# A change to a kernel

A Trainium2 kernel in Tile. Each change is traced through the code before it is run; then its result is given, and at the end why.

## The inputs

From the reference program:

~~~python
kernel_name = 'mk_conv_attn_hybrid_d2_conv_nchw384_2a8d00'
~~~

The reference program's inputs, by name, type and shape:

~~~text
x: float32 [8, 384, 32, 32]
L0_conv_qkv_w: float32 [384, 1152]
L0_conv_qkv_b: float32 [1152]
L0_conv_proj_w: float32 [384, 384]
L0_conv_proj_b: float32 [384]
L0_conv_mlp_w1: float32 [2, 192]
L0_conv_mlp_b1: float32 [192]
L0_conv_mlp_w2: float32 [192, 8]
L0_conv_mlp_b2: float32 [8]
L1_attn_qkv_w: float32 [1152, 384]
L1_attn_proj_w: float32 [384, 384]
L1_attn_proj_b: float32 [384]
L1_ffn_W1: float32 [1536, 384]
L1_ffn_b1: float32 [1536]
L1_ffn_W2: float32 [384, 1536]
L1_ffn_b2: float32 [384]
~~~

## The kernel

This version passes the check below. Parts that the changes do not touch are left out, as marked.

~~~python
from contextlib import ExitStack
import concourse.bass as bass
import concourse.tile as tile
from concourse import bass_isa, mybir
from concourse._compat import with_exitstack
from concourse.bass import ts
from concourse.masks import make_identity
F32 = mybir.dt.float32
F32R = mybir.dt.float32r
AF = mybir.ActivationFunctionType
ALU = mybir.AluOpType
AX = mybir.AxisListType
PSUM = bass.MemoryType.PSUM
DRAM = bass.MemoryType.DRAM
P = 128
QP = P // 2
B, C, IH, IW = 8, 384, 32, 32
N = IH * IW
KC = C // P
MT = N // P
HALF = 512
NH = N // HALF
H0, D0 = 8, 48
S0 = 64
NP0 = H0 // 2
NF0 = NP0 - 1
FR = D0 // NF0
HID = 192
HC = HID // 2
RW = 2 * IW - 1
NREL = RW * RW
QROWS = P // IW
GW = 2 * IH - QROWS
GROUPS = 32
H1, D1 = 6, 64
NP1 = H1 // 2
FF = 4 * C
FC = FF // P
NG = 5
# ... lines 40 to 43 left out
class _Later:
    def __init__(self):
        self.due = []
    def after(self, steps, work):
        self.due.append([steps, work])
    def step(self):
        for d in self.due:
            d[0] -= 1
        ready = [d for d in self.due if d[0] <= 0]
        self.due = [d for d in self.due if d[0] > 0]
        for d in ready:
# ... lines 55 to 58 left out
def _pipeline(units, first, second):
    held = []
    for u in units:
        held.append((u, first(u)))
        if len(held) > LAG:
            second(*held.pop(0))
    for h in held:
        second(*h)
class _Shared:
    def __init__(self, tc, ctx):
        nc = tc.nc
        self.pool = ctx.enter_context(tc.tile_pool(name="s_pool", bufs=1))
        self.ps = ctx.enter_context(tc.tile_pool(name="s_ps", bufs=4, space=PSUM))
        self.rsqrt = self.pool.tile([P, 1], F32, tag="rsqrt", name="rsqrt")
        nc.gpsimd.memset(self.rsqrt, -0.5)
        self.ones = self.pool.tile([P, P], F32, tag="ones", name="ones")
        nc.gpsimd.memset(self.ones, 1.0)
    def mm2(self, name):
        return self.ps.tile([P, NH, HALF], F32, tag="p", name=name)
    def image(self, name):
# ... lines 79 to 135 stand in the diff
    kept = keep.enter_context(tc.tile_pool(name="a_kept", bufs=1, side="right"))
    with ExitStack() as ctx:
        const = ctx.enter_context(tc.tile_pool(name="a_const", bufs=1))
        qkp = ctx.enter_context(tc.tile_pool(name="a_qk", bufs=NP0))
        ep = ctx.enter_context(tc.tile_pool(name="a_e", bufs=9))
        small = ctx.enter_context(tc.tile_pool(name="a_small", bufs=2))
        dram = keep.enter_context(tc.tile_pool(name="a_dram", bufs=2, space=DRAM))
        mm2 = shared.mm2
        rsqrt = shared.rsqrt
        def etile(name, shape=(P, N)):
            return ep.tile(list(shape), F32, tag="e", name=name)
        def flat2(t):
            return t.rearrange("p h q -> p (h q)")
        later = _Later()
        over = kept.tile([P, 1], F32, tag="over", name="over")
        nc.gpsimd.memset(over, -1.0)
        SP = S0 - D0
        v = const.tile([P, MT, H0, S0], F32, tag="v", name="v")
        nc.gpsimd.memset(v, 1.0)
        def backwards(last, *dims):
            dims = [(1, n) if isinstance(n, int) else n for n in dims]
            return bass.AP(last.tensor, last.offset, [last.ap[0]] + [[-s, n] for s, n in dims])
        QT, QN = 32, 2 * HALF
        rel = etile("rel")
        w1 = const.tile([P, HID], F32, tag="w1", name="w1")
        b1 = const.tile([HC, 2], F32, tag="b1", name="b1")
        w2 = const.tile([HC, 2, QT], F32, tag="w2", name="w2")
        b2 = const.tile([P, 1], F32, tag="b2", name="b2")
        nc.vector.memset(rel, 0.0)
        nc.vector.memset(w2, 0.0)
        nc.vector.memset(b2, 0.0)
        for g in range(P // QT):
            at = g * QN
# ... lines 169 to 181 stand in the diff
            for k in range(KC):
                nc.sync.dma_start(t[:, k], x[b, ts(k, P)].rearrange("p h w -> p (h w)"))
            return t
        first = load(0)
        grow = const.tile([P, H0, GW, IW], F32, tag="grow", name="grow")
        assert FR == S0 - D0
        both = shared.weights("w0")
        wqk = both[:, 0 : KC * 2 * C].rearrange(
            "p (k s h d) -> p k s h d", k=KC, s=2, d=S0
        )
        wv = both[:, KC * 2 * C :].rearrange("p (k c) -> p k c", k=KC)
        bqk = const.tile([P, 2, NF0], F32, tag="bqk", name="bqk")
        bv = const.tile([P, C], F32, tag="bv", name="bv")
        wp = kept.tile([P, NF0, C], F32, tag="wp", name="wp")
        wl = kept.tile([P, C], F32, tag="wl", name="wl")
        bp = kept.tile([P, KC], F32, tag="bp", name="bp")
        nc.gpsimd.memset(wl, 0.0)
        qkv_w, qkv_b = ins["L0_conv_qkv_w"], ins["L0_conv_qkv_b"]
        raw = grow.rearrange("p h w x -> p (h w x)")[:, 0 : KC * 2 * C].rearrange(
            "p (k s c) -> p k s c", k=KC, s=2
        )
        nc.sync.dma_start(
# ... lines 204 to 209 stand in the diff
                nc.vector.tensor_copy(
                    wqk[:, :, s, :, 0:D0],
                    raw[:, :, s, 0:whole].rearrange("p k (h d) -> p k h d", d=D0),
                )
                for j in range(2):
                    at = whole + j * D0
                    nc.vector.tensor_copy(
                        wqk[:, :, s, j::2, D0:S0],
                        raw[:, :, s, at : at + D0].rearrange("p k (c d) -> p k c d", d=FR),
                    )
        def load_bias_qk():
            with nc.allow_non_contiguous_dma(reason="a bias, once"):
                for j in range(2):
                    for row, n, at, step in (
                        (j * S0, D0, j * D0, 2 * D0),
# ... lines 225 to 239 stand in the diff
                for row, n, at, step in (
# ... lines 241 to 255 stand in the diff
            hids = {}
            for k in range(2):
                for a in range(2):
                    ph = mm2(f"ph{r}{k}{a}")
                    for i in range(2):
                        g = 2 * a + i
                        nc.tensor.matmul(
                            ph[0:HC, i], w1[g * QT : g * QT + 2, ts(k, HC)],
                            rel[g * QT : g * QT + 2, ts(r, HALF)], start=True, stop=True,
                        )
                    hid = etile(f"hid{r}{k}{a}", (HC, 2, HALF))
                    nc.scalar.activation(
                        hid.rearrange("p i q -> p (i q)"), ph[0:HC].rearrange("p i q -> p (i q)"),
                        AF.Gelu, bias=b1[:, k : k + 1],
                    )
                    hids[k, a] = hid
            return hids
        tiny = const.tile([P, 2], F32, tag="tiny", name="tiny")
        nc.gpsimd.memset(tiny, 0.0)
        def table_part(r, hids):
            pb = mm2(f"pb{r}")
            for k in range(2):
                for g in range(P // QT):
                    nc.tensor.matmul(
                        pb[ts(g, QT), 0], w2[:, k, :], hids[k, g // 2][:, g % 2],
                        start=(k == 0), stop=(k == 1),
                    )
            part = etile(f"part{r}", (P, HALF))
            nc.vector.tensor_scalar_add(backwards(part[:, HALF - 1 : HALF], HALF), pb[:, 0], b2)
            for g in range(P // QT):
                at = g * QN + r * HALF
                n = min(HALF, NREL - at)
                nc.sync.dma_start(
                    table[:, NREL - at - n : NREL - at],
                    part[g * QT : g * QT + H0, HALF - n : HALF],
                )
        def grow_load(h, c, staged):
            run = (WR - 1) * RW + IW
            wide = oT[:, staged, 0 : WR * RW] if staged else etile(f"wide{h}_{c}", (P, WR * RW))
            for dy in range(QROWS):
                src = table[h : h + 1, :]
                at = src.offset + NREL - 1 - (WR * (c + 1) + QROWS - 2 - dy) * RW - 2 * (IW - 1)
                nc.sync.dma_start(
                    wide[ts(dy, IW), 0:run], bass.AP(src.tensor, at, [[1, IW], [1, run]])
                )
            return wide
        def grow_turn(h, c, wide):
            last = (WR - 1) * RW + IW - 1
            turned = backwards(wide[:, last : last + 1], (RW, WR), IW)
            if c % 2 == 0:
                nc.scalar.copy(grow[:, h, ts(c, WR), :], turned)
            else:
                nc.vector.tensor_copy(grow[:, h, ts(c, WR), :], turned)
        def group_norm(b, xn):
            stats = small.tile([P, KC, NH, 6], F32, tag="gst", name=f"gst{b}")
            there = dram.tile([C, NH * 6], F32, tag="there", name=f"there{b}")
            back = dram.tile([C, 2], F32, tag="back", name=f"back{b}")
# ... lines 313 to 319 left out
            def gather():
                with nc.allow_non_contiguous_dma(reason="statistics"):
# ... lines 322 to 329 left out
            def scatter():
# ... lines 331 to 336 left out
                nc.gpsimd.tensor_copy(of, mv.unsqueeze(1).to_broadcast([GROUPS, C // GROUPS, 2]))
                with nc.allow_non_contiguous_dma(reason="statistics"):
# ... lines 339 to 351 left out
        def project_qk(b, xn):
            qk = {
                pair: qkp.tile([P, 2, N], F32, tag="qk", name=f"qk{b}_{pair}") for pair in range(NP0)
            }
            for pair in range(NF0):
                t = qk[pair]
                for s in range(2):
                    pq = mm2(f"pq{b}_{pair}_{s}")
# ... lines 360 to 369 left out
                    bias = bqk[:, s, pair : pair + 1]
                    if s == 0:
                        nc.vector.tensor_scalar(
                            t[:, s], flat2(pq), bias, D0**-0.5, ALU.add, ALU.mult
                        )
                    else:
                        nc.scalar.activation(t[:, s], flat2(pq), AF.Identity, bias=bias)
                    later.step()
                for j in range(2):
                    nc.sync.dma_start(
                        qk[NF0][j * S0 + pair * FR : j * S0 + (pair + 1) * FR],
                        t[j * S0 + D0 : (j + 1) * S0],
                    )
            return qk
        def project_v(b, xn):
            for m2 in range(MT // 2):
                pv = mm2(f"pv{b}_{m2}")
                for i in range(2):
                    for k in range(KC):
                        nc.tensor.matmul(
                            pv[:, i, 0:C], xn[:, k, ts(2 * m2 + i, P)], wv[:, k, :],
                            start=(k == 0), stop=(k == KC - 1),
                        )
                for i in range(2):
                    nc.vector.tensor_add(
                        v[:, 2 * m2 + i, :, SP:S0],
                        pv[:, i, 0:C].rearrange("p (h d) -> p h d", d=D0),
                        bv.rearrange("p (h d) -> p h d", d=D0),
                    )
                later.step()
        acc = {}
        def scores(b, qk, u, weigh):
            pair, h, m2 = u
            s = [mm2(f"s{b}_{pair}_{h}_{m2}_{j}") for j in range(2)]
            for i in range(2):
                for c in range(2):
                    for j in range(2):
                        rows = slice(j * S0, j * S0 + D0)
# ... lines 408 to 412 left out
            w0 = GW - IH - QROWS * 2 * m2 + h * IH // NH
            es = []
            for j in range(2):
                e = etile(f"e{b}_{pair}_{h}_{m2}_{j}")
                near = grow[:, 2 * pair + j, w0, 0:1]
                nc.vector.tensor_add(
                    e.rearrange("p (i q) -> p i q", i=2), s[j],
                    bass.AP(near.tensor, near.offset, [near.ap[0], [-QROWS * IW, 2], [1, HALF]]),
                )
                nc.scalar.activation(e, e, AF.Exp)
                es.append(e)
# ... lines 424 to 426 left out
        def weigh(b, u, es):
            pair, h, m2 = u
            if m2 == 0:
                acc[b, pair] = mm2(f"o{b}_{pair}_{h}")
            po = acc[b, pair]
            for i in range(2):
                for r in range(2):
                    keys = ts(r, QP)
                    for j in range(2):
                        nc.tensor.matmul(
                            po[ts(j, S0), r], v[keys, 2 * m2 + i, 2 * pair + j, :],
# ... lines 438 to 449 left out
        def divide(b, pair):
            o = oT[:, pair]
            sd = dram.tile([2, N], F32, tag="sd", name=f"sd{b}_{pair}")
            rd = dram.tile([2, N], F32, tag="rd", name=f"rd{b}_{pair}")
            mine = sums[:, b, pair]
            inv = kept.tile([P, 2 * N // P], F32, tag="inv", name=f"inv{b}_{pair}", bufs=2)
            for j in range(2):
                nc.sync.dma_start(sd[j : j + 1], oT[j * S0 : j * S0 + 1, pair])
            with nc.allow_non_contiguous_dma(reason="sums"):
                nc.sync.dma_start(mine, sd.rearrange("j (p c) -> (j p) c", c=2 * N // P))
                nc.gpsimd.tensor_tensor(inv, mine, over.to_broadcast([P, 2 * N // P]), ALU.pow)
                nc.sync.dma_start(rd.rearrange("j (p c) -> (j p) c", c=2 * N // P), inv)
            rb = []
            def spread():
                rb.append(kept.tile([P, N], F32, tag="rb", name=f"rb{b}_{pair}"))
                for j in range(2):
                    nc.sync.dma_start(rb[0][ts(j, S0)], rd[j].partition_broadcast(S0))
                later.after(2, multiply)
            def multiply():
                nc.gpsimd.tensor_mul(o, o, rb[0])
                if b == B - 1:
                    if pair < NF0:
                        for j in range(2):
                            nc.gpsimd.memset(oT[j * S0 : j * S0 + SP, pair], 0.0)
                elif pair == NF0:
                    for c in range(NF0):
                        for j in range(2):
                            row = j * S0 + SP + c * FR
                            nc.sync.dma_start(
                                oT[j * S0 : j * S0 + SP, c], oT[row : row + FR, pair]
                            )
            later.after(2 if pair == NF0 else 3, spread)
        pps = {}
        def products(b, m, pairs):
            if (b, m) not in pps:
                pps[b, m] = mm2(f"pp{b}_{m}")
            for k in pairs:
                for h in range(NH):
                    nc.tensor.matmul(
                        pps[b, m][:, h], (wp[:, k] if k < NF0 else wl)[:, ts(m, P)],
                        oT[:, k, ts(h, HALF)],
                        start=(k == 0), stop=(k == (NF0 if b == B - 1 else NF0 - 1)),
                    )
        def residuals(b, temp):
            res = []
            for m in range(KC):
                res.append(temp(f"res{b}_{m}"))
                nc.sync.dma_start(res[m], x[b, ts(m, P)].rearrange("p h w -> p (h w)"))
            return res
        def project_out(b, res, pairs):
            for m in range(KC):
                products(b, m, pairs)
                nc.vector.scalar_tensor_tensor(
                    res[m], flat2(pps[b, m]), bp[:, m : m + 1], res[m], ALU.add, ALU.add
                )
                nc.sync.dma_start(x1[b][ts(m, P), :], res[m])
        units = [
# ... lines 507 to 523 stand in the diff
            for _ in range(n):
                part = parts.pop(0)
                waiting.append((*part, grow_load(*part, staged)))
        def grow_turns(n):
# ... lines 528 to 541 stand in the diff
                done = held.pop(0) if len(held) == LAG else None
                held.append(
                    (u, scores(b, qk, u, lambda: weigh(b, *done) if done else None))
                )
                if i == (8 if b == 0 else 1) and b + 1 < B:
                    xn = load(b + 1)
                    for at, stage in zip((5, 6, 7, 10, 13), group_norm(b + 1, xn)):
                        later.after(at, stage)
# ... lines 550 to 556 stand in the diff
            if b + 1 < B:
                qk = project_qk(b + 1, xn)
            for done in held:
                finish = weigh(b, *done)
                if finish is not None:
                    finish()
            if b + 1 < B:
                project_v(b + 1, xn)
        for m in range(KC):
            products(B - 1, m, range(NF0))
        later.finish()
    def load_rest(temp):
        rest.extend(residuals(B - 1, temp))
    def finish():
        project_out(B - 1, rest, range(NF0, NP0))
        keep.close()
    rest = []
    return load_rest, finish
def _range_check(tc, sums, flag, temp):
    nc = tc.nc
    every = sums.rearrange("p b n c -> p (b n c)")
    good, bad = [], []
    def over():
        good.append(temp("good"))
# ... lines 581 to 583 left out
    def worst():
        nc.vector.tensor_scalar(good[0], good[0], -1.0, 1.0, ALU.mult, ALU.add)
        bad.extend((temp("bad"), temp("worst")))
# ... lines 587 to 594 left out
def _layer0_shifted(tc, ins, x1):
    nc = tc.nc
    x = ins["x"]
    with ExitStack() as ctx:
        const = ctx.enter_context(tc.tile_pool(name="g_const", bufs=1))
# ... lines 600 to 604 left out
        nc.sync.dma_start(gmat, ins["gmat"].rearrange("(k p) c -> p k c", p=P))
        wqk = const.tile([P, KC, 2, H0, S0], F32, tag="wqk", name="wqk")
        wv = const.tile([P, KC, C], F32, tag="wv", name="wv")
        bqk = const.tile([P, 2, NP0], F32, tag="bqk", name="bqk")
        bv = const.tile([P, C], F32, tag="bv", name="bv")
        wp = const.tile([P, NP0, C], F32, tag="wp", name="wp")
        bp = const.tile([P, KC], F32, tag="bp", name="bp")
# ... lines 612 to 614 left out
        qkv_w, qkv_b = ins["L0_conv_qkv_w"], ins["L0_conv_qkv_b"]
        for k in range(KC):
            for s in range(2):
                nc.sync.dma_start(
                    wqk[:, k, s, :, 0:D0],
                    qkv_w[ts(k, P), ts(s, C)].rearrange("p (h d) -> p h d", d=D0),
                )
        nc.sync.dma_start(wv, qkv_w[:, 2 * C : 3 * C].rearrange("(k p) c -> p k c", p=P))
        nc.sync.dma_start(bv, qkv_b[2 * C : 3 * C].partition_broadcast(P))
        for h in range(H0):
            rows = slice((h % 2) * S0, (h % 2) * S0 + D0)
            for s in range(2):
                at = s * C + h * D0
                nc.sync.dma_start(bqk[rows, s, h // 2 : h // 2 + 1], qkv_b[at : at + D0].unsqueeze(1))
            nc.sync.dma_start(wp[rows, h // 2, :], ins["L0_conv_proj_w"][ts(h, D0), :])
        with nc.allow_non_contiguous_dma(reason="a bias, once"):
            nc.sync.dma_start(bp, ins["L0_conv_proj_b"].rearrange("(k p) -> p k", p=P))
        grow = const.tile([P, H0, GW, IW], F32, tag="grow", name="grow")
        _relative_bias(tc, ins, grow)
        xp = ctx.enter_context(tc.tile_pool(name="g_x", bufs=1))
        one = ctx.enter_context(tc.tile_pool(name="g_one", bufs=1))
        two = ctx.enter_context(tc.tile_pool(name="g_two", bufs=2))
        sp = ctx.enter_context(tc.tile_pool(name="g_s", bufs=4))
        small = ctx.enter_context(tc.tile_pool(name="g_small", bufs=4))
        ps_s = ctx.enter_context(tc.tile_pool(name="g_ps_s", bufs=2, space=PSUM))
        ps_t = ctx.enter_context(tc.tile_pool(name="g_ps_t", bufs=2, space=PSUM))
        ps_m = ctx.enter_context(tc.tile_pool(name="g_ps_m", bufs=2, space=PSUM))
        v = one.tile([P, MT, H0, S0], F32, tag="v", name="v")
# ... lines 643 to 645 left out
        def load(b):
            t = xp.tile([P, KC, N], F32, tag="x", name="x")
            nc.sync.dma_start(t, x[bass.ds(b, 1)].rearrange("o (k p) h w -> p (o k) (h w)", p=P))
            return t
        def group_norm(b, xt, xn):
# ... lines 651 to 656 left out
            pm = mm(f"gm")
            for m in range(KC):
                for k in range(KC):
                    nc.tensor.matmul(
                        pm[:, m : m + 1], gmat[:, k, ts(m, P)], mv[:, k, 0:1],
# ... lines 662 to 664 left out
            nc.vector.tensor_copy(gmean, pm[:, 0:KC])
# ... lines 666 to 677 left out
            nc.scalar.activation(rstd, pv[:, 0:KC], AF.Sqrt, bias=gn_eps)
            nc.vector.reciprocal(rstd, rstd)
            for k in range(KC):
                nc.vector.tensor_scalar(
                    xn[:, k, :], xt[:, k, :], gmean[:, k : k + 1], rstd[:, k : k + 1],
                    ALU.subtract, ALU.mult,
                )
        def project_v(b, xn):
            for mt in range(MT):
                pv = mm(f"pv{mt}")
                for k in range(KC):
                    nc.tensor.matmul(
                        pv[:, 0:C], xn[:, k, ts(mt, P)], wv[:, k, :],
                        start=(k == 0), stop=(k == KC - 1),
                    )
                nc.vector.tensor_add(
                    v[:, mt, :, 0:D0],
                    pv[:, 0:C].rearrange("p (h d) -> p h d", d=D0),
                    bv.rearrange("p (h d) -> p h d", d=D0),
                )
        def project_qk(b, pair, xn):
            qk = two.tile([P, 2, N], F32, tag="qk", name=f"qk{pair}")
            for s in range(2):
                for h in range(NH):
# ... lines 702 to 709 left out
                    bias = bqk[:, s, pair : pair + 1]
                    if s == 0:
                        nc.vector.tensor_scalar(
                            qk[:, s, ts(h, HALF)], pq, bias, D0**-0.5, ALU.add, ALU.mult
                        )
                    else:
                        nc.scalar.activation(qk[:, s, ts(h, HALF)], pq, AF.Identity, bias=bias)
            return qk
        def batch(b, xt):
            xn = one.tile([P, KC, N], F32, tag="xn", name=f"xn")
            group_norm(b, xt, xn)
            project_v(b, xn)
            oT = one.tile([P, NP0, N], F32, tag="oT", name=f"oT")
            qks, pts = {}, {}
            def scores(u):
# ... lines 725 to 730 left out
                rows = slice(j * S0, j * S0 + D0)
                s = ps_s.tile([P, N], F32, tag="s", name="s" + name)
# ... lines 733 to 737 left out
                e = sp.tile([P, N], F32, tag="e", name="e" + name)
                mx = small.tile([P, 1], F32, tag="mx", name="mx" + name)
                w0 = GW - IH - QROWS * t
                nc.vector.tensor_tensor_reduce(
                    out=e, in0=s, in1=grow[:, h, w0 : w0 + IH, :].rearrange("p w c -> p (w c)"),
                    scale=1.0, scalar=-3.4e38, op0=ALU.add, op1=ALU.max, accum_out=mx,
# ... lines 744 to 747 left out
                nc.scalar.activation(e, e, AF.Exp, bias=nmx, accum_out=den)
# ... lines 749 to 752 left out
            def weigh(u, e):
# ... lines 754 to 770 left out
                rows = slice(j * S0, (j + 1) * S0)
# ... lines 772 to 783 left out
            for h in range(NH):
                for m in range(KC):
# ... lines 786 to 792 left out
                    nc.vector.scalar_tensor_tensor(xs, pp, bp[:, m : m + 1], xs, ALU.add, ALU.add)
# ... lines 794 to 796 left out
def _relative_bias(tc, ins, grow):
    nc = tc.nc
    with ExitStack() as ctx:
        once = ctx.enter_context(tc.tile_pool(name="r_once", bufs=1))
        pool = ctx.enter_context(tc.tile_pool(name="r_pool", bufs=2))
        psum = ctx.enter_context(tc.tile_pool(name="r_psum", bufs=2, space=PSUM))
        dram = ctx.enter_context(tc.tile_pool(name="r_dram", bufs=1, space=DRAM))
        rel = once.tile([2, NREL], F32, tag="rel", name="rel")
        w1 = once.tile([2, HID], F32, tag="w1", name="w1")
        b1 = once.tile([HC, 2], F32, tag="b1", name="b1")
        w2 = once.tile([HC, 2, H0], F32, tag="w2", name="w2")
        b2 = once.tile([H0, 1], F32, tag="b2", name="b2")
        nc.sync.dma_start(rel, ins["rel"])
        nc.sync.dma_start(w1, ins["L0_conv_mlp_w1"])
        with nc.allow_non_contiguous_dma(reason="a bias, once"):
# ... lines 812 to 815 left out
        for at in range(0, NREL, HALF):
# ... lines 817 to 833 left out
        for h in range(H0):
# ... lines 835 to 841 left out
            last = wide[:, GW - 1, IW - 1 : IW]
# ... lines 843 to 845 left out
def _layer1(tc, ins, x1, out, shared, start, before=None, check=None):
    nc = tc.nc
    with ExitStack() as ctx:
        def pool(name, bufs):
            return ctx.enter_context(tc.tile_pool(name=name, bufs=bufs, reuse_waits="tile"))
# ... lines 851 to 853 left out
        work = pool("b_work", 16)
        small = pool("b_small", 2)
        dram = ctx.enter_context(tc.tile_pool(name="b_dram", bufs=2, space=DRAM))
        later = _Later()
        mm2 = shared.mm2
        rsqrt, ones = shared.rsqrt, shared.ones
        def wtile(name, shape=(P, N)):
            return work.tile(list(shape), F32, tag="w", name=name)
        def flat2(t):
            return t.rearrange("p h q -> p (h q)")
        def load(b):
            if b % 2 == 0:
                t = shared.image(f"bx{b}")
            else:
                t = xp.tile([P, KC, N], F32, tag="x", name=f"bx{b}")
            nc.sync.dma_start(t, x1[b].rearrange("(k p) n -> p k n", p=P))
            return t
# ... lines 871 to 882 left out
        wqkv, first = start.wqkv, start.image
        wp = chunked("L1_attn_proj_wT", C)
        bp = per_partition("L1_attn_proj_b")
        b1 = per_partition("L1_ffn_b1")
        b2 = per_partition("L1_ffn_b2")
        wide = room = w1 = w2 = None
        def rest_of_pools():
# ... lines 890 to 895 left out
            w2 = room.tile([P, FC, C], F32R, tag="w2", name="w2")
        tiny = const.tile([P, 2], F32, tag="tiny", name="tiny")
        nc.gpsimd.memset(tiny, 0.0)
        heads = const.tile([P, 32], F32, tag="heads", name="heads")
# ... lines 900 to 926 left out
        def token_stats(name, c):
            nc.gpsimd.tensor_scalar(c, c, 1.0 / C, 1.0, ALU.mult, ALU.mult)
            mean, var = c[:, 0], c[:, 1]
# ... lines 930 to 934 left out
        def project_qk(b, pair, s, xt, dst, sq, step=True):
# ... lines 936 to 942 left out
            def take():
                t = qkp.tile([P, N], F32, tag="qk", name=f"qk{b}_{pair}_{s}")
                if s == 0:
                    nc.vector.tensor_copy(t, flat2(pq))
                else:
                    nc.vector.tensor_copy(
                        t.rearrange("c (m p) -> c p m", m=MT),
                        flat2(pq).rearrange("c (p m) -> c p m", m=MT),
                    )
                dst[pair, s] = t
                q = wtile(f"qsq{b}_{pair}_{s}")
                nc.scalar.activation(q, flat2(pq), AF.Square)
                sq[pair, s] = q
# ... lines 956 to 1020 left out
        def sign_weights(name, weights, chunks, size):
            raw = []
            mine = small.tile([P, NG], F32, tag="mine", name=f"mine{name}")
            mean = small.tile([P, NG], F32, tag="mean", name=f"mean{name}")
            def load():
                for g in range(NG):
                    raw.append(wtile(f"raw{name}{g}", (P, chunks, size)))
                    nc.sync.dma_start(
                        raw[g], ins[name].rearrange("(k p) c -> p k c", p=P)[:, :, ts(g, size)]
                    )
            def total(g):
                nc.vector.tensor_reduce(mine[:, g : g + 1], raw[g], AX.XY, ALU.add)
            def means():
                pm = mm2(f"gm{name}")
                nc.tensor.matmul(pm[:, 0, 0:NG], ones, mine, start=True, stop=True)
                nc.vector.tensor_scalar_mul(mean, pm[:, 0, 0:NG], -1.0 / (size * chunks * P))
# ... lines 1037 to 1088 left out
        def weigh(b, oT, u, es):
# ... lines 1090 to 1093 left out
            for i in range(2):
                for r in range(2):
                    keys = ts(r, QP)
                    for j in range(2):
                        at = pair * P + j * D1
# ... lines 1099 to 1159 left out
        def store(b, xt, k):
            nc.sync.dma_start(out[b, ts(k, P)].rearrange("p h w -> p (h w)"), xt[:, k])
        def layer_norm(b, xt, c):
            high = wide.tile([P, KC, N], F32R, tag="o", name=f"un{b}")
            parts = []
# ... lines 1165 to 1169 left out
            shift, scale = wtile(f"ls{b}"), wtile(f"lc{b}")
# ... lines 1171 to 1190 left out
            return parts, finish
        def largest(name, parts):
            mine = small.tile([P, 1], F32, tag="qm", name="qm" + name)
            nc.vector.tensor_reduce(mine, parts, AX.X, ALU.max)
# ... lines 1195 to 1201 left out
        def evict(y, py, bias, parts, m, engine):
            if engine is nc.scalar:
                nc.scalar.activation(y, flat2(py), AF.Identity, bias=bias[:, m : m + 1])
            else:
                nc.vector.tensor_scalar_add(y, flat2(py), bias[:, m : m + 1])
            nc.vector.tensor_reduce(
                parts[:, m : m + 1], y, AX.X, ALU.max, apply_absolute_value=True
            )
        def feed_forward_1(b, un, between):
            y1, py = [], {}
            parts = small.tile([P, FC], F32, tag="parts1", name=f"parts1_{b}")
            def products(m, k):
                if k == 0:
                    py[m] = mm2(f"y1p{b}_{m}")
# ... lines 1216 to 1224 left out
            for m in range(FC):
# ... lines 1226 to 1229 left out
                evict(y, py[m], b1, parts, m, nc.scalar)
                y1.append(y)
                later.step()
                if m == 4:
                    between()
            top = largest(f"1_{b}", parts)
            quant_scale(top)
            return y1, top
        class Supply:
            def __init__(self, b, ys, r):
                self.b, self.ys, self.r = b, ys, r
                self.parts = {}
            def gelu(self, k):
                if k < FC:
                    nc.scalar.activation(self.ys[k], self.ys[k], AF.Gelu, scale=self.r)
            def split(self, k):
# ... lines 1246 to 1248 left out
                high = work.tile([P, N], F32R, tag="w", name=f"hy{self.b}_{k}")
                low = work.tile([P, N], F32R, tag="w", name=f"ly{self.b}_{k}")
                nc.vector.tensor_scalar_min(high, y, QTOP)
                nc.vector.scalar_tensor_tensor(
                    low, y, QTOP, high.bitcast(F32), ALU.min, ALU.subtract
                )
                self.parts[k] = high, low
        def feed_forward_2(b, supply, between, xt):
            py = [mm2(f"y2p{b}_{m}") for m in range(KC)]
            def products(k, m):
                for i in range(2):
                    for h in range(NH):
                        nc.tensor.matmul(
                            py[m][:, h], w2[:, k, ts(m, P)], supply.parts[k][i][:, ts(h, HALF)],
                            start=(k == 0 and i == 0), stop=(k == FC - 1 and i == 1),
                        )
            for k in range(FC):
# ... lines 1266 to 1271 left out
                later.step()
# ... lines 1273 to 1275 left out
            nc.scalar.activation(tiny[:, 1:2], tiny[:, 0:1], AF.Exp)
            y2 = wide.tile([P, KC, N], F32, tag="o", name=f"y2_{b}")
            parts = small.tile([P, KC], F32, tag="parts2", name=f"parts2_{b}")
            for m in range(KC):
                evict(y2[:, m], py[m], b2, parts, m, nc.vector if m == 1 else nc.scalar)
            top = largest(f"2_{b}", parts)
            def add(k):
# ... lines 1283 to 1288 left out
                store(b, xt, k)
            for k in range(KC):
                later.after(k + 1, lambda k=k: add(k))
        def head_rows(b):
            return dram.tile([NP1, 8, HALF], F32, tag="hs", name=f"hd{b}")
        def attention_inputs(b, xt, rest=()):
# ... lines 1295 to 1307 left out
            for work in rest:
                work()
                later.step()
# ... lines 1311 to 1319 left out
        xt = first
        for name, weights, shape, at, totals, means, signs in (
            ("L1_ffn_W1T", lambda: w1, (KC, FF // NG), 2, (5, 5, 5, 6, 6), 8, (9, 9, 9, 10, 10)),
            ("L1_ffn_W2T", lambda: w2, (FC, C // NG), 7, (10, 11, 12, 13, 14), 16, (17, 18, 19, 22, 23)),
        ):
            stages = sign_weights(name, weights, *shape)
            later.after(at, stages[0])
            later.after(means, stages[2])
            for g in range(NG):
                later.after(totals[g], lambda g=g, stages=stages: stages[1](g))
                later.after(signs[g], lambda g=g, stages=stages: stages[3](g))
        later.after(1, rest_of_pools)
        qk, kc = attention_inputs(0, xt)
        behind = None
        for b in range(B):
# ... lines 1335 to 1337 left out
            if b == 1 and check is not None:
                for i, stage in enumerate(check(wtile)):
                    later.after(2 * i + 5, stage)
            held = []
            for i, u in enumerate(units):
                done = held.pop(0) if len(held) == LAG else None
                held.append(
# ... lines 1345 to 1348 left out
                later.step()
                if i == 3:
# ... lines 1351 to 1353 left out
                    oT = wide.tile([P, KC, N], F32, tag="o", name=f"oT{b}")
                    ahead = load(b + 1) if more else None
            if not more:
# ... lines 1357 to 1359 left out
                later.finish()
                project_out(b, oT, xt, lambda m: store(b, xt, m))
                break
            if not ffn:
                def last(i, b=b, oT=oT, held=held):
# ... lines 1365 to 1367 left out
                nqk, nkc = attention_inputs(b + 1, ahead, [lambda: last(0), lambda: last(1)])
                behind = lambda b=b, oT=oT, xt=xt: project_out(
                    b, oT, xt, lambda m: store(b, xt, m)
                )
            else:
# ... lines 1373 to 1385 left out
                project_out(b, oT, xt, lambda m: fsq.append(square(f"f{b}", xt, m)))
# ... lines 1387 to 1393 left out
                take = project(1, 1, step=False)
                normal()
                take()
# ... lines 1397 to 1403 left out
                take = project(2, 0, step=False)
                supply.split(0)
                take()
                project(2, 1)
                def between_2(k):
                    if k == 0:
                        head_sums(b + 1, 2, sq, d)
                        normalise(2, 6, 3)
                    elif k == 4:
                        token_stats(f"a{b + 1}", tk)
                    elif k > 4 and (k - 5) % 2 == 0:
                        scale_v(tk, (k - 5) // 2)
                feed_forward_2(b, supply, between_2, xt)
            xt, qk, kc = ahead, nqk, nkc
@with_exitstack
# ... lines 1419 to 1431 stand in the diff
        )
    out_of_range = tc.nc.values_load(flag[0:1, 0:1])
    with tc.If(out_of_range > 0):
# ... lines 1435 to 1446 stand in the diff
    "L0_conv_mlp_b1", "L0_conv_mlp_w2", "L0_conv_mlp_b2", "L1_attn_proj_b", "L1_ffn_b1", "L1_ffn_b2",
]
_TRANSPOSED = ["L1_attn_qkv_w", "L1_attn_proj_w", "L1_ffn_W1", "L1_ffn_W2"]
def _constants(np):
    axis = np.arange(-(IH - 1), IH, dtype=np.float32) / np.float32(IH - 1)
    rel = np.stack([np.repeat(axis, RW), np.tile(axis, RW)])
    group = np.arange(C) // (C // GROUPS)
    gmat = np.where(group[:, None] == group[None, :], np.float32(GROUPS / C), np.float32(0))
    return {"rel": rel.astype(np.float32), "gmat": gmat.astype(np.float32)}
def kernel(**inputs):
    import numpy as _np
    import concourse.bacc as _bacc
    import concourse.tile as _tile
    from concourse import mybir as _mybir
    from concourse.bass_utils import run_bass_kernel_spmd as _run
# ... lines 1462 to 1472 left out
    out = nc.dram_tensor("out_0_dram", (B, C, IH, IW), F32, kind="ExternalOutput").ap()
# ... lines 1474 to 1477 left out
~~~

## The check

Each version is built for the chip and then run in the instruction-level simulator with its race detector on. The run must end, and the outputs must be finite and agree with the reference within bounds. A version can fail by a data race, a semaphore race, a deadlock, NaN or inf, wrong values, a read of memory that it has not written, or a refusal by the build. The simulator fills memory that was never written with NaN and refuses most reads of bytes that still belong to an earlier tile. Tile gives a tile its slot at its first write; tiles of one tag take their slots in the order in which the code first writes them, while other ready work may be reordered; a deadlock over slots is found when the kernel is built. The race detector takes semaphore waits and drains, with what follows from them, as order. Queue order serves between TensorE's matmuls and transposes, except in the row-tile case below; on another engine it does not order a compute instruction's write after an earlier compute instruction's read, whatever the distance. It also counts as data races, when nothing orders them, two engines on one PSUM bank and 32-partition quadrant, reads included; two matmuls from different row tiles of one tiling mode into one bank and quadrant; and two Pool instructions in which different Q7 cores both read or both write the same 16 partitions, the cores being counted from each operand's start partition. A wait on an engine's compute instruction covers its earlier compute instructions. Most reads of SBUF or PSUM bytes last written under another tensor's name are refused, padding included.

## Change 1, to the kernel above

~~~diff
--- before.py
+++ after.py
@@ -79,57 +79,54 @@
         return self.pool.tile([P, KC, N], F32, tag="x", name=name)
     def weights(self, name):
         return self.pool.tile([P, KC * 3 * C], F32, tag="w", name=name)
-class _Start:
-    def __init__(self, tc, ins, x1, shared):
-        self.nc, self.ins, self.x1, self.shared = tc.nc, ins, x1, shared
-    def load_weights(self):
-        self.wqkv = self.shared.weights("wqkv").rearrange("p (k c) -> p k c", k=KC)
-        self.nc.sync.dma_start(
-            self.wqkv, self.ins["L1_attn_qkv_wT"].rearrange("(k p) c -> p k c", p=P)
+class _Weights:
+    def __init__(self, tc, ins, ready, shared):
+        self.nc, self.ins, self.ready, self.shared = tc.nc, ins, ready, shared
+    def load(self, here, mean):
+        self.w = here.rearrange("p (k c) -> p k c", k=KC)
+        self.mean = mean
+        self.nc.scalar.dma_start(
+            self.w, self.ins["L1_attn_qkv_wT"].rearrange("(k p) c -> p k c", p=P)
         )
-    def load_image(self):
-        self.image = self.shared.image("bx0")
-        self.nc.sync.dma_start(self.image, self.x1[0].rearrange("(k p) n -> p k n", p=P))
-    def means(self, temp, at, n):
-        nc = self.nc
-        pm = self.shared.mm2(f"cm{at}")
-        for h in range(-(-n // HALF)):
-            w = min(HALF, n - h * HALF)
-            for k in range(KC):
-                cols = slice(at + h * HALF, at + h * HALF + w)
-                nc.tensor.matmul(
-                    pm[:, h, :w], self.shared.ones, self.wqkv[:, k, cols],
-                    start=(k == 0), stop=(k == KC - 1),
-                )
-        self.mean = temp(f"cmean{at}")
-        nc.scalar.activation(
-            self.mean[:, :n], pm.rearrange("p h q -> p (h q)")[:, :n], AF.Copy, scale=1.0 / C
-        )
-    def subtract(self, at, n):
-        for k in range(KC):
-            w = self.wqkv[:, k, at : at + n]
-            self.nc.gpsimd.tensor_sub(w, w, self.mean[:, :n])
+    def means(self):
+        self.sums = []
+        for at in range(0, 3 * C, 2 * HALF):
+            pm = self.shared.mm2(f"cm{at}")
+            n = min(2 * HALF, 3 * C - at)
+            for h in range(-(-n // HALF)):
+                w = min(HALF, n - h * HALF)
+                for k in range(KC):
+                    cols = slice(at + h * HALF, at + h * HALF + w)
+                    self.nc.tensor.matmul(
+                        pm[:, h, :w], self.shared.ones, self.w[:, k, cols],
+                        start=(k == 0), stop=(k == KC - 1),
+                    )
+            self.sums.append((at, n, pm.rearrange("p h q -> p (h q)")))
+    def take(self):
+        for at, n, pm in self.sums:
+            self.nc.vector.tensor_scalar_mul(self.mean[:, at : at + n], pm[:, :n], 1.0 / C)
+    def subtract(self, k):
+        self.nc.gpsimd.tensor_sub(self.w[:, k], self.w[:, k], self.mean)
     def heads(self, k):
         nc = self.nc
-        w = self.wqkv[:, k, 0 : 2 * C].rearrange("p (h d) -> p h d", d=D1)
+        w = self.w[:, k, 0 : 2 * C].rearrange("p (h d) -> p h d", d=D1)
         hm = self.shared.pool.tile([P, 2 * H1], F32, tag="hm", name=f"hm{k}")
         nc.vector.tensor_reduce(hm, w, AX.X, ALU.add)
         nc.gpsimd.tensor_scalar(hm, hm, 1.0 / D1, 1.0, ALU.mult, ALU.mult)
         nc.gpsimd.tensor_sub(w, w, hm.unsqueeze(2).to_broadcast([P, 2 * H1, D1]))
-    def stages(self, temp):
-        first, rest = (0, 2 * HALF), (2 * HALF, 3 * C - 2 * HALF)
-        return [
-            (5, self.load_weights),
-            (6, self.load_image),
-            (10, lambda: self.means(temp, *first)),
-            (11, lambda: self.subtract(*first)),
-            (12, lambda: self.means(temp, *rest)),
-            (14, lambda: self.subtract(*rest)),
-            (19, lambda: self.heads(0)),
-            (21, lambda: self.heads(1)),
-            (23, lambda: self.heads(2)),
-        ]
-def _layer0(tc, ins, x1, sums, shared, beside):
+    def store(self):
+        self.nc.sync.dma_start(self.ready, self.w.rearrange("p k c -> p (k c)"))
+class _Start:
+    def __init__(self, tc, ready, x1, shared):
+        self.nc, self.ready, self.x1, self.shared = tc.nc, ready, x1, shared
+    def load_weights(self):
+        w = self.shared.weights("wqkv")
+        self.nc.sync.dma_start(w, self.ready)
+        self.wqkv = w.rearrange("p (k c) -> p k c", k=KC)
+    def load_image(self):
+        self.image = self.shared.image("bx0")
+        self.nc.sync.dma_start(self.image, self.x1[0].rearrange("(k p) n -> p k n", p=P))
+def _layer0(tc, ins, x1, sums, shared, weights, beside):
     nc = tc.nc
     x = ins["x"]
     keep = ExitStack()
@@ -169,13 +166,14 @@
             n = min(QN, NREL - at)
             nc.scalar.dma_start(rel[g * QT : g * QT + 2, 0:n], ins["rel"][:, at : at + n])
             nc.scalar.dma_start(w1[g * QT : g * QT + 2], ins["L0_conv_mlp_w1"])
-        with nc.allow_non_contiguous_dma(reason="a bias, once"):
-            nc.scalar.dma_start(b1, ins["L0_conv_mlp_b1"].rearrange("(k p) -> p k", p=HC))
-            nc.scalar.dma_start(
-                w2[:, :, 0:H0], ins["L0_conv_mlp_w2"].rearrange("(k p) h -> p k h", p=HC)
-            )
-        for g in range(P // QT):
-            nc.scalar.dma_start(b2[g * QT : g * QT + H0], ins["L0_conv_mlp_b2"].unsqueeze(1))
+        def load_hidden_rest():
+            with nc.allow_non_contiguous_dma(reason="a bias, once"):
+                nc.sync.dma_start(b1, ins["L0_conv_mlp_b1"].rearrange("(k p) -> p k", p=HC))
+                nc.sync.dma_start(
+                    w2[:, :, 0:H0], ins["L0_conv_mlp_w2"].rearrange("(k p) h -> p k h", p=HC)
+                )
+            for g in range(P // QT):
+                nc.sync.dma_start(b2[g * QT : g * QT + H0], ins["L0_conv_mlp_b2"].unsqueeze(1))
         table = dram.tile([H0, NREL], F32, tag="table", name="table", bufs=1)
         def load(b):
             t = shared.image(f"xn{b}")
@@ -204,6 +202,9 @@
             raw.rearrange("p k s c -> p k (s c)"),
             qkv_w[:, 0 : 2 * C].rearrange("(k p) c -> p k c", p=P),
         )
+        load_hidden_rest()
+        late = grow[:, H0 - 3 :].rearrange("p h w x -> p (h w x)")
+        weights.load(late[:, GW * IW : GW * IW + KC * 3 * C], late[:, 0 : 3 * C])
         def place_weights_qk():
             whole = 2 * NF0 * D0
             for s in range(2):
@@ -225,15 +226,15 @@
                         (j * S0 + D0, FR, (2 * NF0 + j) * D0, FR),
                     ):
                         for s in range(2):
-                            nc.sync.dma_start(
+                            nc.scalar.dma_start(
                                 bqk[row : row + n, s],
                                 bass.AP(
                                     qkv_b.tensor, qkv_b.offset + s * C + at, [[1, n], [step, NF0]]
                                 ),
                             )
         def load_weights_v_out():
-            nc.sync.dma_start(wv, qkv_w[:, 2 * C : 3 * C].rearrange("(k p) c -> p k c", p=P))
-            nc.sync.dma_start(bv, qkv_b[2 * C : 3 * C].partition_broadcast(P))
+            nc.scalar.dma_start(wv, qkv_w[:, 2 * C : 3 * C].rearrange("(k p) c -> p k c", p=P))
+            nc.scalar.dma_start(bv, qkv_b[2 * C : 3 * C].partition_broadcast(P))
             pw = ins["L0_conv_proj_w"]
             for j in range(2):
                 last = (2 * NF0 + j) * D0
@@ -241,15 +242,15 @@
                     (j * S0 + SP, D0, j * D0, 2 * D0),
                     (j * S0, FR, last, FR),
                 ):
-                    nc.sync.dma_start(
+                    nc.scalar.dma_start(
                         wp[row : row + n],
                         bass.AP(
                             pw.tensor, pw.offset + at * C, [[C, n], [step * C, NF0], [1, C]]
                         ),
                     )
-                nc.sync.dma_start(wl[j * S0 + SP : (j + 1) * S0], pw[last : last + D0])
+                nc.scalar.dma_start(wl[j * S0 + SP : (j + 1) * S0], pw[last : last + D0])
             with nc.allow_non_contiguous_dma(reason="a bias, once"):
-                nc.sync.dma_start(bp, ins["L0_conv_proj_b"].rearrange("(k p) -> p k", p=P))
+                nc.scalar.dma_start(bp, ins["L0_conv_proj_b"].rearrange("(k p) -> p k", p=P))
         oT = kept.tile([P, NP0, N], F32, tag="oT", name="oT")
         WR = GW // 4
         def hidden(r):
@@ -507,17 +508,24 @@
             (pair, h, m2) for pair in range(NP0) for h in range(NH) for m2 in range(MT // 2)
         ]
         stages = group_norm(0, first)
+        nc.scalar.activation(tiny[:, 1:2], tiny[:, 0:1], AF.Gelu)
         for stage in stages[:3]:
             stage()
         place_weights_qk()
         hids = [hidden(r) for r in range(2)]
+        weights.means()
         stages[3]()
+        table_part(0, hids[0])
+        table_part(1, hids[1])
+        nc.scalar.activation(tiny[:, 1:2], tiny[:, 0:1], AF.Exp)
         load_bias_qk()
+        load_weights_v_out()
         stages[4](nc.vector)
-        load_weights_v_out()
-        table_part(0, hids[0])
-        later.after(1, lambda: table_part(1, hids[1]))
-        nc.scalar.activation(tiny[:, 1:2], tiny[:, 0:1], AF.Exp)
+        weights.take()
+        for i in range(KC):
+            later.after(i + 1, lambda i=i: weights.subtract(i))
+            later.after(i + 4, lambda i=i: weights.heads(i))
+        later.after(KC + 5, weights.store)
         parts = [(h, c) for h in range(H0) for c in range(4)]
         waiting = []
         def grow_loads(n, staged=None):
@@ -528,14 +536,16 @@
             for _ in range(n):
                 grow_turn(*waiting.pop(0))
         for i, n in enumerate((3, 3, 3, 3, 2, 2, 2, 2)):
-            later.after(i + 3 + (i > 3), lambda n=n: grow_turns(n))
-            later.after(i + 2, lambda n=n: grow_loads(n))
+            later.after(i + 2 + (i > 3), lambda n=n: grow_turns(n))
+            if i == 0:
+                grow_loads(n)
+            else:
+                later.after(i, lambda n=n: grow_loads(n))
         for i in range(len(parts) - 20):
             later.after(i + 11, lambda: grow_turns(1))
             later.after(i + 8, lambda i=i: grow_loads(1, 1 + i % NF0))
         qk = project_qk(0, first)
         project_v(0, first)
-        with_last = beside(etile)
         for b in range(B):
             held = []
             for i, u in enumerate(units):
@@ -550,7 +560,7 @@
                 if i == 3 and b > 0:
                     project_out(b - 1, residuals(b - 1, etile), range(NF0))
                 if b == B - 1:
-                    for at, work in with_last:
+                    for at, work in beside:
                         if at == i:
                             work()
                 later.step()
@@ -1419,13 +1429,17 @@
 def tile_conv_attn_hybrid(ctx: ExitStack, tc: tile.TileContext, ins, out):
     dram = ctx.enter_context(tc.tile_pool(name="x1", bufs=1, space=DRAM))
     x1 = dram.tile([B, C, N], F32, tag="x1", name="x1")
+    ready = dram.tile([P, KC * 3 * C], F32, tag="ready", name="ready")
     state = ctx.enter_context(tc.tile_pool(name="state", bufs=1))
     flag = state.tile([P, 1], mybir.dt.int32, tag="flag", name="flag")
     sums = state.tile([P, B, NP0, 2 * N // P], F32, tag="sums", name="sums")
     with ExitStack() as main, tc.manual_schedule():
         shared = _Shared(tc, main)
-        start = _Start(tc, ins, x1, shared)
-        before = _layer0(tc, ins, x1, sums, shared, start.stages)
+        start = _Start(tc, ready, x1, shared)
+        before = _layer0(
+            tc, ins, x1, sums, shared, _Weights(tc, ins, ready, shared),
+            [(5, start.load_weights), (6, start.load_image)],
+        )
         _layer1(
             tc, ins, x1, out, shared, start, before,
             lambda temp: _range_check(tc, sums, flag, lambda name: temp(name, (P, HALF))),
@@ -1435,12 +1449,9 @@
         _layer0_shifted(tc, ins, x1)
         with ExitStack() as again, tc.manual_schedule():
             shared = _Shared(tc, again)
-            start = _Start(tc, ins, x1, shared)
-            late = again.enter_context(tc.tile_pool(name="late", bufs=2))
-            for _, stage in start.stages(
-                lambda name: late.tile([P, N], F32, tag="t", name=name)
-            ):
-                stage()
+            start = _Start(tc, ready, x1, shared)
+            start.load_weights()
+            start.load_image()
             _layer1(tc, ins, x1, out, shared, start)
 _AS_IS = [
     "x", "L0_conv_qkv_w", "L0_conv_qkv_b", "L0_conv_proj_w", "L0_conv_proj_b", "L0_conv_mlp_w1",
~~~

### Trace

**Step 1. Hunks in order.**
- `_Start` splits in two. `_Weights` loads, centres and stores the layer 1 qkv weight. `_Start` only reloads it from DRAM tile `ready` and loads image `bx0`. Touched: shared tag "p" (PSUM), "hm", "w", "x".
- `_layer0` takes `weights`, and `beside` becomes a list.
- The loads of b1, w2 and b2 become `load_hidden_rest`, on the sync queue.
- After the `raw` DMA: `load_hidden_rest()`, then `weights.load` into slices of `grow`.
- `load_bias_qk` and `load_weights_v_out` move to the scalar queue.
- Start sequence: an early Gelu on `tiny`, then `weights.means()`, both table parts at once, and `take`; `subtract`, `heads` and `store` are deferred.
- Grow loads and turns: most come earlier, by one or two steps.
- Entry: new DRAM tile `ready`; the fallback path loads from it, and pool `late` is gone.

**Step 2. Do the scratch slices of `grow` fit and stay apart?** GW = 64 - 4 = 60, so one head is 60*32 = 1920 elements. `late` starts at head 5 and holds 5760. `here` is 1920..1920+3456 = 5376, inside heads 6 and 7. `mean` is 0..1152, inside head 5. `raw` is `[:, 0 : KC * 2 * C]`, that is 0..2304, heads 0 and 1. None overlap. `late` merges contiguous dims, and `"p (k c) -> p k c"` with k=3 gives c=1152. The bounds hold.

**Step 3. Could a grow turn overwrite the scratch before `store` is issued?** Steps: `subtract(i)` at 1, 2, 3; `heads(i)` at 4, 5, 6; `store` at KC+5 = 8. The eight first batches turn 3+3+3+3+2+2+2+2 = 20 parts, which are heads 0..4 (four parts each). The batch turns fall at 2, 3, 4, 5, 7, 8, 9, 10. The remaining 12 parts are turned at i+11: head 5 at 11..14, head 6 at 15..18, head 7 at 19..22. All come after step 8 in program order. The store's read precedes the turn's write in the trace, so Tile inserts the WAR wait on DMA completion. The same tensor name `grow` covers every byte, so no other tile's data is read.

**Step 4. Is each scratch byte written before it is read?** `self.w` is filled whole by `self.nc.scalar.dma_start(self.w, ...)`: [P, 3, 1152] on both sides. `mean` is filled by `take`: at=0, n=1024, then at=1024, n=128, total 1152. `subtract` reads [P, 1152] against [P, 1152]. `cm1024` is written only in `pm[:, 0, :128]`, and `take` reads `pm[:, :128]` flattened, which is those columns. `cm0` writes both banks with 512 columns each and is read in 1024. Nothing unwritten is read.

**Step 5. PSUM slots: can `cm0` and `cm1024` deadlock the tag?** Tag "p" has bufs=4, each two 2 KiB banks, all eight banks. The eight `ph` tiles come first and each frees after its Gelu. Then `cm0`, `cm1024`, `pb0`, `pb1` are four live at most, if the omitted stages hold none. Both `pb` free after `tensor_scalar_add`, issued within `table_part`. The `cm` tiles free at `weights.take()`, which precedes `project_qk(0, first)` and its first `pq`. For its data `take` needs only the cm matmuls, which need the scalar DMA, with no earlier owner of those bytes, and `ones`, memset at the start. No cycle forms. The bodies of `stages[3]` and `stages[4]` are partly left out; their PSUM use is not printed.

**Step 6. PSUM banks and row tiles.** The hidden matmuls use row tiles at 32g with K=2, while `cm` uses all 128 rows. Could a `cm` matmul enter a bank that a row-tile write still occupies? A slot passes to `cm` only after the Gelu that reads `ph`, a ScalarE instruction that itself waited for the matmuls. The k-group has `start=(k == 0)` per bank h, and the two groups sit in different banks, so the zero-region warning of the Trainium skill's PSUM page does not bite. `take` on VectorE is alone in those banks.

**Step 7. Tag "e", bufs=9.** `rel` plus eight `hid` fill nine. `part0` takes the slot of `rel`, last read in `hidden(1)`. `part1` takes one freed by `table_part(0)`. Then `grow_loads(3)` runs after both parts. Live wides: 3 at once, step 1 adds 3 = 6, step 2 turns 3 (registered before the load of i=2) then loads 3 = 6, step 3 the same, step 4: 3 out, 2 in = 5, step 5: 4, step 6: 6, step 7: 2 out, 2 in = 6, then down to 0 at 10. Never above nine. `project_qk` gives 6 steps and `project_v` 4, so by the first `scores` all "e" wides are turned. Staged loads from step 8 use `oT` chunks 1..3. The FIFO `waiting` pops 20 parts by step 10, then part 20 at step 11, whose load was at step 8. The order is consistent.

**Step 8. Is the table complete before the first load?** Both `table_part(0, ...)` and `table_part(1, ...)` are called ahead of the `grow_loads(n)` for i=0, so every column of `table` has its writer earlier in the trace. The skill's DMA page says that one queue does not order dependent DMAs; Tile's semaphore for the RAW on `table` does, as the reads go through `src.tensor`.

**Step 9. Moved loads.** `b1`, `w2` and `b2` are loaded before `hidden(r)` and `table_part`, and after the memsets of `w2` and `b2`. `bqk` is loaded before `project_qk`; `wv` and `bv` before `project_v`; `wl` after its Pool memset. All are plain F32 copies without cast, legal from the scalar queue. The strided biases remain under `allow_non_contiguous_dma`. The scalar queue blocks on none of its own later work.

**Step 10. Other operands.** `tiny` is created and memset before the units list. Column 1 is written by Gelu and then Exp on one engine, a WAW that Tile tracks. Pool ops in `subtract` and `heads` touch SBUF only and full partitions, so each core meets its own rows. `heads` reads a `hm` filled by `tensor_reduce`; tag "hm" with bufs=1 turns over at steps 4, 5, 6, each finished in its call.

**Step 11. Values and the round trip.** The old code subtracted the mean over C per column, then the per-head mean over D1; so does the new one, with `1.0 / C` and the same head code. `ready` is [P, 3456], written as `"p k c -> p (k c)"` and read back as `"p (k c) -> p k c"`. `load_weights` runs at unit 5 of the last batch. Tag "w" has one slot, held by `w0`, whose last reads, `project_qk(B-1)` and `project_v(B-1)`, come before that loop. `bx0` at unit 6 is as before. The fallback reads the `ready` stored by the main path, and its pool stays open in `ctx`. The printed uses in `_layer1` are `start.wqkv` and `start.image`; both exist.

**Step 12. Weighing.** No fault was found. The riskiest new access is the scratch in heads 5..7 of `grow`, closed by `later.after(KC + 5, weights.store)` against `later.after(i + 11, lambda: grow_turns(1))`. The residual doubt is the left-out `group_norm` stages and their slots. The forecast is a pass.

Verdict before the run: it passes the check (chance of passing: 88 in 100).

### Result

The version read memory that it had not written, or went out of bounds.

~~~text
RuntimeError: Attempt to read data for sbuf tensor grow_118 (id: 18) accessed memory that's partially uninitialized
~~~

## Trying a fix

The message says that a read of `grow` met bytes never written. `parts` starts with H0*4 = 32 entries. The change calls `grow_loads(n)` at once for i == 0, which pops three before `for i in range(len(parts) - 20):` is evaluated. The range becomes 29 - 20 = 9, not 12 as step 3 assumes, so only 20 + 9 = 29 parts are turned. Head 7, c = 1, 2, 3 (rows 15 to 59) stays unturned. The weight scratch covers its first 5376 - 3840 = 1536 elements, rows 0 to 47. At pair 3, j = 1, h = 1, m2 = 0, w0 = 44: the read of rows 40 to 59 meets rows 48 to 59 unwritten; earlier reads there got stale weights. The repair must count 12 independently of earlier pops; keeping the early load preserves the change.

~~~diff
--- before.py
+++ after.py
@@ -542,5 +542,5 @@
             else:
                 later.after(i, lambda n=n: grow_loads(n))
-        for i in range(len(parts) - 20):
+        for i in range(4 * H0 - 20):
             later.after(i + 11, lambda: grow_turns(1))
             later.after(i + 8, lambda i=i: grow_loads(1, 1 + i % NF0))
~~~

With 4 * H0 - 20 = 12, all 32 parts are loaded and turned, the last at step 22, before pair 3 begins at unit 24. The staged loads keep their three `oT` chunks, each turned before its next load. No tile is added. Head 5 is first turned at step 11, after the store at step 8. A later fault in the `ready` round trip may have been hidden, but none is visible, so a pass is likely. Chance of passing: 90 in 100.

The patched version passed the check.

The pass confirms that the missing parts were the whole fault the check could see: the weight scratch, the round trip through `ready` and the earlier loads hold as they stand. The patched version was not run on a chip. The patch cures the fault, because each part of `grow` has its turn again before `scores` reads it. It adds no order beyond the kernel's own turns and gives up nothing of the change.

## Why change 1 failed

A `range` bound is evaluated once, when the loop that registers the work starts, not when the deferred work runs. Before the change every `grow_loads` was deferred, so `parts` was still whole at that line and `len(parts)` happened to equal `4 * H0`.

By the code, a chip would add weights or leftover bytes as bias: harm (not run).

The trace in hindsight. Step 3 went wrong: "The remaining 12 parts are turned at i+11: head 5 at 11..14, head 6 at 15..18, head 7 at 19..22." It did not evaluate `len(parts)` where it stands after the change. Step 7 did note that `grow_loads(3)` runs after both table parts, yet did not follow its `parts.pop(0)` into the next loop's bound, a few printed lines further on. The last turn falls at step 19 with part 28, head 7, c = 0.

Step 4 asked whether the scratch is written before it is read, but not whether the whole of `grow` is written before `scores` reads it; its "Nothing unwritten is read." holds for the scratch alone. Step 12 then named the scratch as the riskiest access and closed it by overwriting order only, citing turns of which three are never registered. The live counts of step 7 for tag "e" hold, since the missing loads are staged ones in `oT`.

To carry over. When a change makes a deferred call run at once, check every later expression evaluated at registration time, such as a `len()` of a list that the call pops, and recount that each part of the buffer still gets its writer.
